# A change to a kernel

A Trainium2 kernel in raw Bass. Each change is traced through the code before it is run; then its result is given, and at the end why.

## The inputs

From the reference program:

~~~python
kernel_name = 'mk_seq_preln_d2_jaxref_r8_146b26'
~~~

The reference program's inputs, by name, type and shape:

~~~text
L0_attn_x: float32 [1, 2048, 128]
L0_attn_w_qkv: float32 [384, 128]
L0_attn_b_qkv: float32 [384]
L0_attn_w_proj: float32 [128, 128]
L0_attn_b_proj: float32 [128]
L0_ffn_w_gate: float32 [352, 128]
L0_ffn_w_up: float32 [352, 128]
L0_ffn_w_down: float32 [128, 352]
L1_attn_w_qkv: float32 [128, 3072]
L1_attn_w_out: float32 [1024, 128]
L1_attn_b_out: float32 [128]
L1_attn_logit_scale: float32 [16, 1, 1]
L1_ffn_ln1_w: float32 [128]
L1_ffn_ln2_w: float32 [128]
L1_ffn_Wq: float32 [128, 128]
L1_ffn_Wk: float32 [128, 32]
L1_ffn_Wv: float32 [128, 32]
L1_ffn_Wo: float32 [128, 128]
L1_ffn_Wr: float32 [128, 8]
L1_ffn_Wg: float32 [8, 128, 256]
L1_ffn_Wu: float32 [8, 128, 256]
L1_ffn_Wd: float32 [8, 256, 128]
~~~

## The kernel

This version passes the check below. Parts that the changes do not touch are left out, as marked.

~~~python
import concourse.bass as bass
from concourse import mybir
from contextlib import ExitStack
from functools import partial
import numpy as np
F32 = mybir.dt.float32
F16 = mybir.dt.float16
BF16 = mybir.dt.bfloat16
U32 = mybir.dt.uint32
ALU = mybir.AluOpType
ACT = mybir.ActivationFunctionType
AX = mybir.AxisListType
P = 128
TOK = 2048
NT = TOK // P
CH = 512
NC = TOK // CH
TPC = CH // P
C = 128
# ... lines 20 to 31 left out
RING = 4
class Chain:
    def __init__(self, eng, sem, base=0):
        self.eng, self.sem, self.base, self.n = eng, sem, base, 0
# ... lines 36 to 57 left out
    def sb(n, shape, dt=F32):
        return ctx.enter_context(nc.sbuf_tensor(name + n, shape, dt))
    sq = sb("sq", [P, NT, C])
    tot, mean, var, dev, rstd, t1, t2 = (sb(n, [P, NT]) for n in ("tot", "mean", "var", "dev", "rstd", "t1", "t2"))
    step = ctx.enter_context(nc.semaphore(name + "step"))
# ... lines 63 to 92 left out
        def sb(n, shape, dt=F32):
            return ctx.enter_context(nc.sbuf_tensor(name + n, shape, dt))
        centred, sq = sb("centred", [P, NT, C]), sb("sq", [P, NT, C])
        tot, mean, var, rstd, dev, t1, t2 = (sb(n, [P, NT]) for n in ("tot", "mean", "var", "rstd", "dev", "t1", "t2"))
        step, to_root, rooted, inv_ready, done, turned, cleared = (
            ctx.enter_context(nc.semaphore(name + n)) for n in (
                "step", "to_root", "rooted", "inv_ready", "done", "turned", "cleared"))
# ... lines 100 to 153 left out
def norm_stage(nc, M, name, src, dst, dstT, subtract_mean=True, weight=None, loads=(), loaded=None,
               clear=()):
    with ExitStack() as ctx:
        vector, scalar, done = norm_rows(nc, M, ctx, name, src, dst, subtract_mean)
        turned = ctx.enter_context(nc.semaphore(name + "turned"))
# ... lines 159 to 194 left out
def local_attention(nc, M, args, norm):
    NQ = 3 * Q4
    SC = float(HD) ** -0.5
    with ExitStack() as ctx:
        def sb(n, shape, dt=F32):
            return ctx.enter_context(nc.sbuf_tensor("la_" + n, shape, dt))
        def sem(n):
            return ctx.enter_context(nc.semaphore("la_" + n))
        wq, wk = sb("wq", [P, NG, NQ]), sb("wk", [P, NG, NQ])
        wv = sb("wv", [P, C])
        wo = sb("wo", [P, NG, C])
# ... lines 206 to 217 left out
        rden = sb("rden", [P, TPC * GH])
        rexp = sb("rexp", [P, TPC, GH, Q4])
        on = sb("on", [P, CH])
# ... lines 221 to 226 left out
        psS = [M.ps[:, n, :] for n in range(3)]
        psB, psO, psD = M.ps[0:Q4, 3, :], M.ps[:, 4, :], M.ps[:, 5, :]
        psM = [M.ps[:, 6 + b, :] for b in range(2)]
        psT = M.ps[:, 6:8, :].bitcast(F16).rearrange("p a b -> p (a b)")
        UNITS = [("q", c, c * CH, (c + 1) * CH) for c in range(NC)]
        UNITS += [("k", c, c * CH, min(PADK, (c + 1) * CH)) for c in range(NC + 1)]
        NU = len(UNITS)
# ... lines 234 to 236 left out
        NS = NC * GH
# ... lines 238 to 242 left out
        def wait(eng, sem, count):
            if count > 0:
                eng.wait_ge(sem, count)
# ... lines 246 to 278 left out
        def make_act(act, g, s):
            for n in range(NU):
                if UNIT_AT[n] == s:
                    kind, c, a, e = UNITS[n]
                    dst, bias, _ = unit(g, n)
                    m = g * (NU + NTOP) + n
                    act.wait_ge(proj, g * NU + n + 1)
                    if n == 0:
                        wait(act, chosen, g * GH)
                    nc.scalar.activation(dst[0:NQ, a:e], psM[m % 2][0:NQ, 0:e - a], ACT.Identity,
                                         bias=bias[:, g:g + 1]).then_inc(q_hi, 1)
            if s == COPY_AT:
                act.wait_ge(mt_turned, g + 1)
                for j in range(2):
                    nc.scalar.activation(q[g % 2][NQ:P, j, :], psT[j * Q4:(j + 1) * Q4, :], ACT.Copy).then_inc(shift_in, 1)
        def make_dve(dve, g, s):
            for n in range(NU):
                if UNIT_AT[n] == s:
                    kind, c, a, e = UNITS[n]
                    dst, bias, r = unit(g, n)
# ... lines 299 to 329 left out
        def score(pe, S):
            g, s = divmod(S, NS)
            c, j = divmod(s, GH)
            K, b = g * NC + c, g % 2
# ... lines 334 to 350 left out
        def values(pe, S):
            g, s = divmod(S, NS)
            c, j = divmod(s, GH)
            K = g * NC + c
# ... lines 355 to 395 left out
        def project_dve(dve, K):
# ... lines 397 to 399 left out
            xs = M.X[:, c * TPC:(c + 1) * TPC, :].rearrange("p t c -> p (t c)")
            nc.vector.tensor_tensor(xs, xs, psD, ALU.add).then_inc(y_added, 1)
        def copy_out(dve, K):
            dve.wait_ge(pv, GH * (K + 1))
            nc.vector.tensor_copy(o[:, K % 2, :], psO).then_inc(o_out, 1)
        STEPS, CHUNKS = NG * NS, NG * NC
        LAGS = (3, 4, 5)
        def late(eng, S, stages):
            for lag, stage in zip(LAGS, stages):
                K, j = divmod(S - lag, GH)
# ... lines 410 to 417 left out
        with nc.Block() as block:
# ... lines 419 to 445 left out
            def _(act):
# ... lines 447 to 449 left out
                for S in range(STEPS):
                    g, s = divmod(S, NS)
                    c, j = divmod(s, GH)
                    K = g * NC + c
# ... lines 454 to 499 left out
def quantize(link, nc, src, dst, scr, n, keep_next=False):
    nb = n // BLK
    u, b, top, inv = (s[:, 0:m] for s, m in zip(scr, (n, n, nb, nb)))
    def blocks(ap):
        return ap.rearrange("p (a i) -> p a i", i=BLK)
    link(nc.vector.tensor_reduce(top, blocks(src), AX.X, ALU.max, apply_absolute_value=True))
# ... lines 506 to 520 left out
def quantized_ffn(nc, M, args, norm):
    WN = 2 * 3 * P + FF
    with ExitStack() as ctx:
        def sb(n, shape, dt=F32):
            return ctx.enter_context(nc.sbuf_tensor("qf_" + n, shape, dt))
        def sem(n):
            return ctx.enter_context(nc.semaphore("qf_" + n))
# ... lines 528 to 546 left out
        def _(dve):
# ... lines 548 to 550 left out
            def rows(c):
# ... lines 552 to 570 left out
            def add(c):
                dve.wait_ge(y_full, c + 1)
                xs = M.X[:, c * TPC:(c + 1) * TPC, :].rearrange("p t c -> p (t c)")
                nc.vector.tensor_tensor(xs, xs, psY, ALU.add).then_inc(y_added, 1)
# ... lines 575 to 590 left out
        def _(act):
# ... lines 592 to 599 left out
            def activate(c, tiles):
                for n in (c * TPC + i for i in tiles):
# ... lines 602 to 604 left out
                    nc.scalar.activation(gate[:, n % 2, :], M.ps[:, 4 + 2 * (n % 2), 0:FF], ACT.Silu).then_inc(act_done, 1)
# ... lines 606 to 608 left out
            for c in range(NC):
                if c + 1 < NC:
                    activate(c + 1, FIRST)
                for m, (a, b) in enumerate(FP):
                    act.wait_ge(h_turned, c + 1)
                    if c >= 1:
                        act.wait_ge(y_full, c)
                    nc.scalar.activation(hqT[0:b - a, m, :], M.ps[0:b - a, m, :], ACT.Copy).then_inc(hT_in, 1)
# ... lines 617 to 621 left out
        def _(pe):
            pe.wait_ge(wq_ready, 1)
            for m in range(3):
                for i, (a, b) in enumerate(FP):
                    src = wq[:, 6 * P + a:6 * P + b] if m == 2 else wq[:, (3 * m + i) * P:(3 * m + i + 1) * P]
                    last = nc.tensor.transpose(M.ps[0:src.shape[1], m, i * P:(i + 1) * P], src, M.identF[:, :])
# ... lines 628 to 639 left out
            def gate_up(c, tiles):
                pe.wait_ge(xT_in, c + 1)
                for i in tiles:
# ... lines 643 to 645 left out
                    xs = xqT[:, c % 2, i * P:(i + 1) * P]
                    nc.tensor.matmul(M.ps[:, 4 + 2 * (n % 2), 0:FF], xs, wT[:, 0, 0:FF], start=True, stop=True).then_inc(gates, 1)
                    nc.tensor.matmul(M.ps[:, 5 + 2 * (n % 2), 0:FF], xs, wT[:, 1, 0:FF], start=True, stop=True).then_inc(ups, 1)
            def turn_hidden(c):
# ... lines 650 to 653 left out
                for m, (a, b) in enumerate(FP):
                    for i in range(TPC):
                        last = nc.tensor.transpose(M.ps[0:b - a, m, i * P:(i + 1) * P], hq[:, c % 2, i, a:b], M.identF[:, :])
                last.then_inc(h_turned, 1)
            def down(c):
                pe.wait_ge(hT_in, 3 * (c + 1))
                if c >= 1:
                    pe.wait_ge(y_added, c)
                for i in range(TPC):
                    for m, (a, b) in enumerate(FP):
                        last = nc.tensor.matmul(psY[:, i * P:(i + 1) * P], hqT[0:b - a, m, i * P:(i + 1) * P],
                                                wT[0:b - a, 2, m * P:(m + 1) * P], start=(m == 0), stop=(m == 2))
                last.then_inc(y_full, 1)
            turn_x(0)
            gate_up(0, range(TPC))
            turn_x(1)
            for c in range(NC):
                if c + 1 < NC:
                    gate_up(c + 1, FIRST)
                turn_hidden(c)
                if c + 1 < NC:
                    gate_up(c + 1, REST)
                down(c)
                if c + 2 < NC:
                    turn_x(c + 2)
DH = 64
NPAIR = NH // 2
LOG_100 = 4.605170185988092
W_UP = 256.0
K_UP, Q_UP = 256.0, 16.0
SAFE = 60.0
def cosine_attention(nc, M, args, norm):
    with ExitStack() as ctx:
        def sb(n, shape, dt=F32):
            return ctx.enter_context(nc.sbuf_tensor("ca_" + n, shape, dt))
        def sem(n):
            return ctx.enter_context(nc.semaphore("ca_" + n))
# ... lines 691 to 696 stand in the diff
        bo = sb("bo", [P, C])
        factor = sb("factor", [P, NH])
        f2 = sb("f2", [P, NH])
# ... lines 700 to 706 stand in the diff
        sq = sb("sq", [P, TPC, 4, DH])
        sums = sb("sums", [P, TPC, 4])
# ... lines 709 to 947 stand in the diff
        PARTS = (slice(0, W3), slice(W3, NPAIR * W3))
        splits = [(w_hi[:, PARTS[0]], w_lo[:, PARTS[0]], w[:, PARTS[0]], W_UP)]
# ... lines 950 to 964 stand in the diff
            nc.scalar.activation(factor[:, :], factor[:, :], ACT.Exp).then_inc(step, 1)
            act.wait_ge(w_in, 64)
            for hi, _, src, up in splits:
# ... lines 968 to 987 stand in the diff
            dve.wait_ge(step, 2)
            nc.vector.tensor_reduce(most[:, :], factor[:, :], AX.X, ALU.max).then_inc(step, 1)
            dve.wait_ge(step, 3)
            nc.vector.tensor_scalar(shift[:, :], most[:, :], -1.0, SAFE, ALU.mult, ALU.add).then_inc(step, 1)
            dve.wait_ge(step, 4)
            nc.vector.tensor_scalar(shift[:, :], shift[:, :], 0.0, None, ALU.min).then_inc(step, 1)
            dve.wait_ge(step, 5)
            nc.vector.scalar_tensor_tensor(out=f2[:, :], in0=factor[:, :], scalar=Q_UP ** 2, in1=factor[:, :], op0=ALU.mult,
                                           op1=ALU.mult).then_inc(step, 1)
            nc.vector.memset(over[:, :, :], 1.0 / K_UP ** 2).then_inc(step, 1)
            dve.wait_ge(step, 7)
            nc.vector.reciprocal(over[:, :, 0:2], f2[:, :].rearrange("p (n h) -> p n h", h=2)).then_inc(step, 1)
            dve.wait_ge(step, 8)
            for n, (hi, lo, src, up) in enumerate(splits):
                dve.wait_ge(hi_in, n + 1)
                nc.vector.scalar_tensor_tensor(out=lo, in0=src, scalar=up, in1=hi, op0=ALU.mult, op1=ALU.subtract
# ... lines 1004 to 1010 stand in the diff
    with ExitStack() as ctx:
        def sb(n, shape, dt=F32):
            return ctx.enter_context(nc.sbuf_tensor("gq_" + n, shape, dt))
        def sem(n):
            return ctx.enter_context(nc.semaphore("gq_" + n))
        wq = sb("wq", [P, NG, 2, NQ])
        wk = sb("wk", [P, 2, NQ])
        wv = sb("wv", [P, GH * HD])
        wo = sb("wo", [P, NG, C])
        cos, sin = sb("cos", [NQ, TOK]), sb("sin", [NQ, TOK])
        maskq = sb("maskq", [P, P], BF16)
        maskk = sb("maskk", [P, P], BF16)
        identB = sb("identB", [P, P], BF16)
        qall = sb("qall", [P, NG, TOK], F16)
        k = sb("k", [P, TOK], F16)
        v = sb("v", [P, NT, GH, Q4])
        q = [sb(f"q{b}", [P, GH, TOK], F16) for b in range(2)]
        part = sb("part", [P, GH, NT, NC])
        top16 = sb("top16", [P, NT, GH])
        mt = sb("mt", [P, NT, GH, Q4], F16)
        prob = sb("prob", [P, 4, 2, CH])
        o = sb("o", [P, 2, CH])
        rden = sb("rden", [P, TPC, GH])
        rexp = sb("rexp", [P, TPC, GH, Q4])
        on = sb("on", [P, CH])
        w_in, proj, qk_raw, turning, qk_rot, qk_hi, qk_lo, vproj, v_in = (
            sem(n) for n in "w_in proj qk_raw turning qk_rot qk_hi qk_lo vproj v_in".split())
# ... lines 1038 to 1040 left out
        def dst(n):
            kind, g, c = units[n]
            cs = slice(c * CH, (c + 1) * CH)
            return (k[0:NQ, cs], k[2 * Q4:NQ, cs], 2 * Q4) if kind == "k" else (qall[0:NQ, g, cs], qall[Q4:2 * Q4, g, cs], Q4)
# ... lines 1045 to 1048 left out
        loads = ((wk[:, :, :], "gq_wk"), (wq[:, :, :, :], "gq_wq"), (cos[:, :], "gq_cos"), (sin[:, :], "gq_sin"),
                 (wv[:, :], "gq_wv"), (wo[:, :, :], "gq_wo"), (maskq[:, :], "gq_maskq"), (maskk[:, :], "gq_maskk"),
                 (identB[:, :], "identB"), (k[NQ:P, :], "gq_krows"))
        norm(loads=[(dst, args[src]) for dst, src in loads], loaded=w_in,
# ... lines 1053 to 1055 left out
        def unit_pe(pe, n):
            kind, g, c = units[n]
# ... lines 1058 to 1060 left out
            for m in range(2):
                lhs = wk[:, m, :] if kind == "k" else wq[:, g, m, :]
                last = nc.tensor.matmul(M.ps[0:NQ, 2 * b + m, :], lhs, M.xT[:, EXT + c * CH:EXT + (c + 1) * CH],
                                        start=True, stop=True)
            last.then_inc(proj, 1)
        def unit_dve(dve, n):
            b, c = n % 2, units[n][2]
            cs = slice(c * CH, (c + 1) * CH)
# ... lines 1069 to 1071 left out
            nc.vector.tensor_tensor(raw[:, b, 0, :], M.ps[0:NQ, 2 * b, :], cos[:, cs], ALU.mult)
            nc.vector.tensor_tensor(raw[:, b, 1, :], M.ps[0:NQ, 2 * b + 1, :], sin[:, cs], ALU.mult).then_inc(qk_raw, 1)
        def unit_pool(pool, n):
            b, c = n % 2, units[n][2]
            cs = slice(c * CH, (c + 1) * CH)
# ... lines 1077 to 1079 left out
            if n >= NFIRST:
                for m, factor in enumerate((cos, sin)):
                    nc.gpsimd.tensor_tensor(raw[:, b, m, :], raw[:, b, m, :], factor[:, cs], ALU.mult).then_inc(turning, 1)
                pool.wait_ge(turning, 2 * (n - NFIRST + 1))
            nc.gpsimd.tensor_tensor(rot[:, b, :], raw[:, b, 0, :], raw[:, b, 1, :], ALU.add).then_inc(qk_rot, 1)
# ... lines 1085 to 1089 left out
        def raw_act(act, n):
# ... lines 1091 to 1093 left out
            nc.scalar.activation(raw[:, b, :, :], M.ps[0:NQ, 2 * b:2 * b + 2, :], ACT.Copy).then_inc(qk_raw, 1)
        def high_act(act, n):
            act.wait_ge(qk_rot, n + 1)
            nc.scalar.activation(dst(n)[0], rot[:, n % 2, :], ACT.Copy).then_inc(qk_hi, 1)
# ... lines 1098 to 1101 left out
        psS = [M.ps[:, 2 * b:2 * b + 2, :] for b in range(2)]
        psO, psD = M.ps[:, 4, :], M.ps[:, 5, :]
# ... lines 1104 to 1108 left out
        STEPS = [(c, kt, jp) for c in range(NC) for kt in range((c + 1) * TPC) for jp in range(2)]
        NS, NTOP = len(STEPS), len(TOPS)
# ... lines 1111 to 1118 left out
        def tops_pe(pe, n, b, units_of_step, alone=False):
# ... lines 1120 to 1141 left out
        def make_pe(pe, n, b, s, alone=False):
            tops_pe(pe, n, b, range(upto[s], upto[s + 1]), alone)
            turn_pe(pe, n, s)
        def make_dve(dve, n, b, s, alone=False):
# ... lines 1146 to 1169 left out
        def make_act(act, n, b, s, alone=False):
            if s == COPY_AT:
                act.wait_ge(mt_turned, n + 2)
                nc.scalar.activation(q[b][NQ:P, 0, :], psT[0:Q4, :], ACT.Copy).then_inc(shift_in, 1)
        def lo_q(c, kt):
            return max(0, kt * P - c * CH)
        def score(pe, n, b, s):
            c, kt, jp = STEPS[s]
            a = lo_q(c, kt)
            diag = kt >= c * TPC
            if s == 0:
                pe.wait_ge(shift_in, (n + 1) * GH + AHEAD)
            pe.wait_ge(probs, n * NS + s + 1)
            for jj in range(2):
                last = nc.tensor.matmul(psS[s % 2][:, jj, a:CH], k[:, kt * P:(kt + 1) * P],
                                        q[b][:, 2 * jp + jj, c * CH + a:(c + 1) * CH], start=True, stop=not diag)
                if diag:
                    last = nc.tensor.matmul(psS[s % 2][:, jj, a:a + P], identB[:, :], maskk[:, :], start=False, stop=True)
            last.then_inc(scores, 1)
        def values(pe, n, b, s):
            c, kt, jp = STEPS[s]
            a = lo_q(c, kt)
            pe.wait_ge(probs, n * NS + s + 3)
            if kt == 0 and jp == 0:
                pe.wait_ge(o_out, n * NC + c + 1 - 1 + AHEAD)
            for jj in range(2):
                j = 2 * jp + jj
                last = nc.tensor.matmul(psO[Q4 * j:Q4 * (j + 1), a:CH], v[:, kt, j, :], prob[:, s % 4, jj, a:CH],
                                        start=(kt == 0), stop=(kt == (c + 1) * TPC - 1))
            last.then_inc(pv, 1)
# ... lines 1200 to 1218 left out
        for s, (c, kt, jp) in enumerate(STEPS):
# ... lines 1220 to 1232 left out
        def attend_pe(pe, n, b, nxt):
# ... lines 1234 to 1254 left out
        def attend_act(act, n, b, nxt):
            for s, (c, kt, jp) in enumerate(STEPS):
                a = lo_q(c, kt)
                act.wait_ge(scores, n * NS + s + 1)
                act.wait_ge(pv, n * NS + s + 1)
                nc.scalar.activation(prob[:, s % 4, :, a:CH], psS[s % 2][:, :, a:CH], ACT.Exp, scale=SC).then_inc(probs, 1)
                if nxt is not None:
                    make_act(act, nxt, 1 - b, s)
        def copy_out(dve, n, c):
            dve.wait_ge(pv, n * NS + 4 + 2 * sum((m + 1) * TPC for m in range(c + 1)))
            nc.vector.tensor_copy(o[:, c % 2, :], psO).then_inc(o_out, 1)
        def finish_dve(dve, n, what, c):
# ... lines 1267 to 1275 left out
            if what == "project":
                dve.wait_ge(y_full, n * NC + c + 1)
                xs = M.xn[:, c * TPC:(c + 1) * TPC, :].rearrange("p t c -> p (t c)")
                nc.vector.tensor_tensor(xs, xs, psD, ALU.add).then_inc(y_added, 1)
        def attend_dve(dve, n, b, nxt):
            for s in range(NS):
                if nxt is not None:
                    make_dve(dve, nxt, 1 - b, s)
                if ends[s] is not None:
                    copy_out(dve, n, ends[s])
                for what, g, c in chunks_late(n, s):
                    finish_dve(dve, g, what, c)
            if nxt is None:
                for what, c in LAST:
                    finish_dve(dve, n, what, c)
# ... lines 1291 to 1298 left out
        with nc.Block() as block:
# ... lines 1300 to 1334 left out
            def _(dve):
                ahead = (shift_in, top_read, top_read, mt_turned, probs, probs, pv, pv, pv, pv, o_out, y_added)
# ... lines 1337 to 1347 left out
FE = 256
def mixture(nc, M, args, norm, out):
    with ExitStack() as ctx:
        def sb(n, shape, dt=F32):
            return ctx.enter_context(nc.sbuf_tensor("mx_" + n, shape, dt))
        def sem(n):
            return ctx.enter_context(nc.semaphore("mx_" + n))
        FT = FE // P
# ... lines 1356 to 1369 left out
        w_in = [sem(f"w_in{b}") for b in range(2)]
# ... lines 1371 to 1373 left out
        NU = NC * FT
# ... lines 1375 to 1380 left out
        def _(sp):
# ... lines 1382 to 1390 left out
            rows = out.rearrange("o (t p) c -> p (o t) c", p=P)
# ... lines 1392 to 1505 left out
            def weigh(e, c):
                dve.wait_ge(y_full, e * NC + c + 1)
                dve.wait_ge(added, e * NC + c + 1)
                V.tensor_tensor(weighed[:, :].rearrange("p (t c) -> p t c", c=C),
                                psY[c % 2].rearrange("p (t c) -> p t c", c=C),
                                spread(gates[:, bass.ds(e, 1), c * TPC:(c + 1) * TPC].rearrange("p a t -> p (a t)"), C),
                                ALU.mult).then_inc(y_read, 1)
                dve.wait_ge(y_read, e * NC + c + 3)
                ts = total[:, c * TPC:(c + 1) * TPC, :].rearrange("p t c -> p (t c)")
                ins = V.tensor_tensor(ts, ts, weighed[:, :], ALU.add)
                ins.then_inc(added, 1)
# ... lines 1517 to 1553 left out
        M = Memory()
        def sb(n, shape, dt=F32):
            return ctx.enter_context(nc.sbuf_tensor(n, shape, dt))
        M.X = sb("x", [P, NT, C])
        M.xn = sb("xn", [P, NT, C])
        M.hn = sb("hn", [P, NT, C])
        M.ln = sb("ln", [P, 2])
        M.den4 = sb("den4", [P, GH])
        M.xT = sb("xT", [P, NTV * P])
        M.identF = sb("identF", [P, P])
        M.identH = sb("identH", [P, P], F16)
        M.heads4 = sb("heads4", [P, GH])
        M.ps = ctx.enter_context(nc.psum_tensor("ps", [P, 8, CH], F32))
# ... lines 1567 to 1609 left out
    inv = (np.float32(1.0) / np.float32(10000.0) ** (np.arange(0, HD, 2, dtype=np.float32) / np.float32(HD))).astype(np.float32)
# ... lines 1611 to 1678 left out
~~~

## The check

Each version is built for the chip and then run in the instruction-level simulator with its race detector on. The run must end, and the outputs must be finite and agree with the reference within bounds. A version can fail by a data race, a semaphore race, a deadlock, NaN or inf, wrong values, a read of memory that it has not written, or a refusal by the build. The simulator fills memory that was never written with NaN and refuses most reads of bytes that still belong to an earlier tile. The race detector takes semaphore waits and drains, with what follows from them, as order. Queue order serves between TensorE's matmuls and transposes, except in the row-tile case below; on another engine it does not order a compute instruction's write after an earlier compute instruction's read, whatever the distance. It also counts as data races, when nothing orders them, two engines on one PSUM bank and 32-partition quadrant, reads included; two matmuls from different row tiles of one tiling mode into one bank and quadrant; and two Pool instructions in which different Q7 cores both read or both write the same 16 partitions, the cores being counted from each operand's start partition. A wait on an engine's compute instruction covers its earlier compute instructions. Most reads of SBUF or PSUM bytes last written under another tensor's name are refused, padding included.

## Change 1, to the kernel above

~~~diff
--- before.py
+++ after.py
@@ -691,6 +691,9 @@
         W3 = 3 * P
         KT = NT
         NSTEP = NC * KT
+        ND = NSTEP // 2
+        DPC = KT // 2
+        STEPS = NPAIR * NSTEP
         w_hi, w_lo = sb("w_hi", [P, NPAIR * W3], F16), sb("w_lo", [P, NPAIR * W3], F16)
         x_hi, x_lo = sb("x_hi", [P, TOK], F16), sb("x_lo", [P, TOK], F16)
         wo = sb("wo", [P, NPAIR * P])
@@ -700,7 +703,7 @@
         most = sb("most", [P, 1])
         shift = sb("shift", [P, 1])
         minus_half = sb("minus_half", [P, TPC * 4])
-        ones = sb("ones", [P, DH])
+        ones = sb("ones", [P, 2])
         qk = sb("qk", [P, NT, 4, DH])
         qkn = sb("qkn", [P, TPC, 4, DH])
         qk16 = sb("qk16", [P, 2, TPC, 4, 2, DH], F16)
@@ -709,239 +712,293 @@
         norm2 = sb("norm2", [P, TPC, 4])
         over = sb("over", [P, NPAIR, 4])
         rnorm = sb("rnorm", [P, TPC, 4])
-        qT = [sb(f"qT{b}", [P, 2, TOK], F16) for b in range(2)]
+        qhh = [sb(f"qhh{b}", [P, 2, TOK], F16) for b in range(2)]
+        qlo = [sb(f"qlo{b}", [P, TOK], F16) for b in range(2)]
         kT = [sb(f"kT{b}", [P, 2, TOK], F16) for b in range(2)]
-        kTs = [sb(f"kTs{b}", [P, 2, TOK], F16) for b in range(2)]
+        khi = [sb(f"khi{b}", [P, TOK], F16) for b in range(2)]
         v = [sb(f"v{b}", [P, KT, P]) for b in range(2)]
         prob = sb("prob", [P, RING, 2, CH])
         w = prob[:, :, :, :].rearrange("p r j n -> p (r j n)")[:, 0:NPAIR * W3]
         acc = sb("acc", [P, 2, 2, CH])
-        rec = sb("rec", [P, CH])
+        rden = sb("rden", [P, 2, 2, TPC])
         on = sb("on", [P, CH])
-        (w_in, step, ready, qkv, qk_in, v_in, squared, reduced, summed, rooted, normed, split_hi, split_lo, turned, t_in, t_swapped,
-         hi_in, lo_in, scores, probs, pv, added, den, inv, o_ready, y_full, y_added) = (sem(n) for n in (
-            "w_in step ready qkv qk_in v_in squared reduced summed rooted normed split_hi split_lo turned t_in t_swapped "
-            "hi_in lo_in scores probs pv added den inv o_ready y_full y_added").split())
+        yw = sb("yw", [P, 2, TPC, C])
+        (w_in, step, ready, qkv, qk_in, v_in, squared, reduced, summed, rooted, normed, split_hi, split_lo, turned, t_in, t_moved,
+         hi_in, lo_in, scores, probs, pv, added, den, rec_in, o_out, y_full, y_read, y_half, y_added) = (sem(n) for n in (
+            "w_in step ready qkv qk_in v_in squared reduced summed rooted normed split_hi split_lo turned t_in t_moved "
+            "hi_in lo_in scores probs pv added den rec_in o_out y_full y_read y_half y_added").split())
         psS = [M.ps[:, 2 * b:2 * b + 2, :] for b in range(2)]
         psO = [M.ps[:, 4 + b, :] for b in range(2)]
         psD = M.ps[:, 6, :]
         psP = M.ps[:, 7, :]
-        PERIOD, TURN, SUM_AT, SPLIT_AT, NU = 12, (4, 7), 6, 10, NC * 2
+        def wait(eng, sem, count):
+            if count > 0:
+                eng.wait_ge(sem, count)
+        PERIOD, TURN, SUM_AT, SPLIT_AT = 6, (4, 5), 4, 7
         PROJECT = {PERIOD * c + i: (c, i) for c in range(NC) for i in range(TPC)}
         TURNS = {PERIOD * (c + 1) + TURN[kind]: (c, kind) for c in range(NC) for kind in range(2)}
         SUMS = {PERIOD * c + SUM_AT: c for c in range(NC)}
         SPLITS = {PERIOD * c + SPLIT_AT: c for c in range(NC)}
+        NU = 2 * NC
+        def turned_before(n, D):
+            return n * NU + sum(d < D for d in TURNS)
+        def projected_before(n, D):
+            return n * NT + sum(d < D for d in PROJECT)
         def projected(t, alone):
             return M.ps[:, t % 4, :] if alone else psP
         def turned_bank(u, alone):
             bank = M.ps[:, 4 + u % 4, :] if alone else psP
             return bank.bitcast(F16).rearrange("p (j n) -> p j n", j=2)
-        def make_pe(pe, n, b, s, alone=False):
-            if s in PROJECT:
-                c, i = PROJECT[s]
+        def make_pe(pe, n, D, alone=False):
+            if D in PROJECT:
+                c, i = PROJECT[D]
                 t = c * TPC + i
-                if not alone:
-                    pe.wait_ge(qk_in, n * NT + t + 1)
-                    pe.wait_ge(v_in, n * NT + t + 1)
-                    if i == 0:
-                        pe.wait_ge(t_in, n * NU + max(c - 1, 0) * 2 + 1)
-                        pe.wait_ge(t_swapped, n * NC + max(c - 1, 0) + 1)
-                elif t >= 4:
-                    pe.wait_ge(qk_in, t - 2)
-                    pe.wait_ge(v_in, t - 2)
-                bank, ts, ws = projected(t, alone)[:, 0:W3], slice(t * P, (t + 1) * P), bass.ds(n * W3, W3)
+                if alone:
+                    wait(pe, qk_in, t - 3)
+                    wait(pe, v_in, t - 3)
+                else:
+                    pe.wait_ge(qk_in, n * NT + t)
+                    pe.wait_ge(v_in, n * NT + t)
+                    pe.wait_ge(t_in, turned_before(n, D))
+                    pe.wait_ge(t_moved, turned_before(n, D))
+                bank, ts, ws = projected(t, alone)[:, 0:W3], slice(t * P, (t + 1) * P), slice(n * W3, (n + 1) * W3)
                 nc.tensor.matmul(bank, x_hi[:, ts], w_hi[:, ws], start=True, stop=False)
                 nc.tensor.matmul(bank, x_hi[:, ts], w_lo[:, ws], start=False, stop=False)
                 nc.tensor.matmul(bank, x_lo[:, ts], w_hi[:, ws], start=False, stop=True).then_inc(qkv, 1)
-            if s in TURNS:
-                c, kind = TURNS[s]
-                pe.wait_ge(split_lo, n * NC + c + 2)
-                if not alone:
-                    if kind == 0:
-                        pe.wait_ge(qk_in, n * NT + min(c + 2, NC) * TPC + 1)
-                        pe.wait_ge(v_in, n * NT + min(c + 2, NC) * TPC + 1)
-                    else:
-                        pe.wait_ge(t_in, n * NU + 2 * c + 2)
-                elif c >= 2:
-                    pe.wait_ge(t_in, 2 * (c - 2) + kind + 2)
-                    pe.wait_ge(t_swapped, c - 2 + kind + 1)
+            if D in TURNS:
+                c, kind = TURNS[D]
+                u = 2 * c + kind
+                pe.wait_ge(split_lo, n * NC + c + 1)
+                if alone:
+                    wait(pe, t_in, u - 3)
+                    wait(pe, t_moved, u - 3)
+                else:
+                    pe.wait_ge(qk_in, projected_before(n, D))
+                    pe.wait_ge(v_in, projected_before(n, D))
+                    pe.wait_ge(t_in, n * NU + u)
+                    pe.wait_ge(t_moved, n * NU + u)
                 for j in range(2):
                     for i in range(TPC):
-                        last = nc.tensor.transpose(turned_bank(2 * c + kind, alone)[:, j, i * P:(i + 1) * P],
+                        last = nc.tensor.transpose(turned_bank(u, alone)[:, j, i * P:(i + 1) * P],
                                                    qk16[:, c % 2, i, 2 * kind + j, :, :].rearrange("p e d -> p (e d)"),
                                                    M.identH[:, :])
                 last.then_inc(turned, 1)
-        def make_act(act, n, b, s, alone=False):
-            if s in PROJECT:
-                t = PROJECT[s][0] * TPC + PROJECT[s][1]
+        def make_act(act, n, D, alone=False):
+            b = n % 2
+            if D in PROJECT:
+                t = PROJECT[D][0] * TPC + PROJECT[D][1]
                 bank = projected(t, alone)
                 act.wait_ge(qkv, n * NT + t + 1)
-                act.wait_ge(normed, n * NC + 1)
+                wait(act, normed, n * NC)
                 nc.scalar.activation(qk[:, t, :, :].rearrange("p a d -> p (a d)"), bank[:, 0:2 * P], ACT.Copy,
                                      scale=1.0 / W_UP).then_inc(qk_in, 1)
                 nc.scalar.activation(v[b][:, t, :], bank[:, 2 * P:W3], ACT.Copy, scale=1.0 / W_UP).then_inc(v_in, 1)
-            if s in SPLITS:
-                c = SPLITS[s]
-                act.wait_ge(normed, n * NC + c + 2)
-                act.wait_ge(turned, n * NU + 2 * c + 1)
+            if D in SPLITS:
+                c = SPLITS[D]
+                act.wait_ge(normed, n * NC + c + 1)
+                wait(act, turned, n * NU + 2 * c - 2)
                 nc.scalar.activation(qk16[:, c % 2, :, :, 0, :].rearrange("p t a d -> p (t a) d"),
                                      qkn[:, :, :, :].rearrange("p t a d -> p (t a) d"), ACT.Copy).then_inc(split_hi, 1)
-            if s in TURNS:
-                c, kind = TURNS[s]
-                act.wait_ge(turned, n * NU + 2 * c + kind + 4)
-                nc.scalar.activation((qT, kT)[kind][b][:, :, c * CH:(c + 1) * CH], turned_bank(2 * c + kind, alone),
-                                     ACT.Copy).then_inc(t_in, 1)
-        def make_dve(dve, n, b, s, alone=False):
-            if s in SUMS and alone:
-                c = SUMS[s]
+            if D in TURNS:
+                c, kind = TURNS[D]
+                cs = slice(c * CH, (c + 1) * CH)
+                act.wait_ge(turned, n * NU + 2 * c + kind + 1)
+                bank = turned_bank(2 * c + kind, alone)
+                if kind == 0:
+                    nc.scalar.activation(qhh[b][0:DH, :, cs], bank[0:DH, :, :], ACT.Copy).then_inc(t_in, 1)
+                else:
+                    nc.scalar.activation(kT[b][:, :, cs], bank, ACT.Copy).then_inc(t_in, 1)
+        def make_dve(dve, n, D, alone=False):
+            b = n % 2
+            if D in SUMS and alone:
+                c = SUMS[D]
                 ts = slice(c * TPC, (c + 1) * TPC)
-                dve.wait_ge(qk_in, (c + 1) * TPC + 1)
+                dve.wait_ge(qk_in, (c + 1) * TPC)
                 nc.vector.tensor_tensor(sq[:, :, :, :], qk[:, ts, :, :], qk[:, ts, :, :], ALU.mult).then_inc(squared, 1)
-            if s in SUMS:
-                dve.wait_ge(squared, n * NC + SUMS[s] + 1)
+            if D in SUMS:
+                c = SUMS[D]
+                dve.wait_ge(squared, n * NC + c + 1)
                 nc.vector.tensor_reduce(sums[:, :, :], sq[:, :, :, :], AX.X, ALU.add).then_inc(reduced, 1)
-                dve.wait_ge(reduced, n * NC + SUMS[s] + 1)
+                dve.wait_ge(reduced, n * NC + c + 1)
                 nc.vector.scalar_tensor_tensor(out=norm2[:, :, :], in0=sums[:, :, :], scalar=1e-24,
-                                               in1=over[:, bass.ds(n, 1), :].broadcast_to([P, TPC, 4]),
+                                               in1=over[:, n:n + 1, :].broadcast_to([P, TPC, 4]),
                                                op0=ALU.max, op1=ALU.mult).then_inc(summed, 1)
-            if s in SPLITS and alone:
-                c = SPLITS[s]
+            if D in SPLITS and alone:
+                c = SPLITS[D]
                 dve.wait_ge(rooted, c + 1)
-                dve.wait_ge(split_lo, c + 1)
+                wait(dve, split_lo, c)
                 scale_rows(nc.vector, c).then_inc(normed, 1)
-            if s in SPLITS:
-                c = SPLITS[s]
+            if D in SPLITS:
+                c = SPLITS[D]
                 dve.wait_ge(split_hi, n * NC + c + 1)
                 hi, lo = (qk16[:, c % 2, :, :, e, :].rearrange("p t a d -> p (t a) d") for e in range(2))
                 nc.vector.tensor_tensor(lo, qkn[:, :, :, :].rearrange("p t a d -> p (t a) d"), hi,
                                         ALU.subtract).then_inc(split_lo, 1)
-            if TURNS.get(s - 1, (0, 0))[1] == 1:
-                c, kind = TURNS[s - 1]
+            if D in TURNS:
+                c, kind = TURNS[D]
                 bank, cs = turned_bank(2 * c + kind, alone), slice(c * CH, (c + 1) * CH)
-                dve.wait_ge(t_in, n * NU + 2 * c + kind + 2)
-                nc.vector.tensor_copy(kTs[b][0:DH, :, cs], bank[DH:P, :, :])
-                nc.vector.tensor_copy(kTs[b][DH:P, :, cs], bank[0:DH, :, :]).then_inc(t_swapped, 1)
+                dve.wait_ge(t_in, n * NU + 2 * c + kind + 1)
+                if kind == 0:
+                    nc.vector.tensor_copy(qhh[b][DH:P, :, cs], bank[0:DH, :, :])
+                    nc.vector.tensor_copy(qlo[b][0:DH, cs], bank[DH:P, 0, :])
+                    nc.vector.tensor_copy(qlo[b][DH:P, cs], bank[DH:P, 1, :]).then_inc(t_moved, 1)
+                else:
+                    nc.vector.tensor_copy(khi[b][0:DH, cs], bank[0:DH, 0, :])
+                    nc.vector.tensor_copy(khi[b][DH:P, cs], bank[0:DH, 1, :]).then_inc(t_moved, 1)
         def scale_rows(engine, c):
             ta = TPC * 4
             return engine.tensor_tensor(qkn[:, :, :, :].rearrange("p t a d -> p (t a) d"),
                                         qk[:, c * TPC:(c + 1) * TPC, :, :].rearrange("p t a d -> p (t a) d"),
                                         rnorm[:, :, :].rearrange("p t a -> p (t a)").unsqueeze(2).broadcast_to([P, ta, DH]),
                                         ALU.mult)
-        def make_pool(pool, n, alone=False):
-            for c in range(NC):
-                ts = slice(c * TPC, (c + 1) * TPC)
-                if not alone:
-                    pool.wait_ge(qk_in, n * NT + (c + 1) * TPC + 1)
-                    pool.wait_ge(summed, n * NC + c + 1)
-                    nc.gpsimd.tensor_tensor(sq[:, :, :, :], qk[:, ts, :, :], qk[:, ts, :, :], ALU.mult).then_inc(squared, 1)
-                pool.wait_ge(summed, n * NC + c + 2)
-                pool.wait_ge(normed, n * NC + c + 1)
-                nc.gpsimd.tensor_tensor(rnorm[:, :, :], norm2[:, :, :], minus_half[:, :].rearrange("p (t a) -> p t a", a=4),
-                                        ALU.pow).then_inc(rooted, 1)
-                if not alone:
-                    pool.wait_ge(rooted, n * NC + c + 1)
-                    pool.wait_ge(split_lo, n * NC + c + 1)
-                    scale_rows(nc.gpsimd, c).then_inc(normed, 1)
-        def score(pe, n, b, s):
+        def make_pool(pool, n, c, alone=False):
+            K = n * NC + c
+            ts = slice(c * TPC, (c + 1) * TPC)
+            if not alone:
+                pool.wait_ge(qk_in, n * NT + (c + 1) * TPC)
+                wait(pool, summed, K)
+                nc.gpsimd.tensor_tensor(sq[:, :, :, :], qk[:, ts, :, :], qk[:, ts, :, :], ALU.mult).then_inc(squared, 1)
+            pool.wait_ge(summed, K + 1)
+            wait(pool, normed, K)
+            nc.gpsimd.tensor_tensor(rnorm[:, :, :], norm2[:, :, :], minus_half[:, :].rearrange("p (t a) -> p t a", a=4),
+                                    ALU.pow).then_inc(rooted, 1)
+            if not alone:
+                pool.wait_ge(rooted, K + 1)
+                wait(pool, split_lo, K)
+                scale_rows(nc.gpsimd, c).then_inc(normed, 1)
+        def where(G):
+            n, s = divmod(G, NSTEP)
             c, kt = divmod(s, KT)
-            pe.wait_ge(probs, n * NSTEP + s + 1)
-            if s == 0:
-                pe.wait_ge(t_in, n * NU + NU + 1)
-                pe.wait_ge(t_swapped, n * NC + NC + 1)
+            return n, c, kt, n * NC + c
+        def score_whole(pe, G):
+            n, c, kt, K = where(G)
+            b = n % 2
+            wait(pe, probs, G - 1)
+            if G % NSTEP == 0:
+                pe.wait_ge(t_in, (n + 1) * NU)
+                pe.wait_ge(t_moved, (n + 1) * NU)
             for j in range(2):
-                qs = qT[b][:, j, c * CH:(c + 1) * CH]
-                nc.tensor.matmul(psS[s % 2][:, j, :], kT[b][:, j, kt * P:(kt + 1) * P], qs, start=True, stop=False)
-                last = nc.tensor.matmul(psS[s % 2][:, j, :], kTs[b][:, j, kt * P:(kt + 1) * P], qs, start=False, stop=True)
+                nc.tensor.matmul(psS[G % 2][:, j, :], kT[b][:, j, kt * P:(kt + 1) * P], qhh[b][:, j, c * CH:(c + 1) * CH],
+                                 start=True, stop=False)
+        def score_rest(pe, G):
+            n, c, kt, K = where(G)
+            b = n % 2
+            for j in range(2):
+                rows = slice(j * DH, (j + 1) * DH)
+                last = nc.tensor.matmul(psS[G % 2][:, j, :], khi[b][rows, kt * P:(kt + 1) * P], qlo[b][rows, c * CH:(c + 1) * CH],
+                                        start=False, stop=True)
             last.then_inc(scores, 1)
-        def values(pe, n, b, s):
-            c, kt = divmod(s, KT)
-            pe.wait_ge(probs, n * NSTEP + s + 3)
+        def values(pe, G):
+            n, c, kt, K = where(G)
+            pe.wait_ge(probs, G + 1)
             if kt == 0:
-                pe.wait_ge(o_ready, n * NC + c + 1)
+                wait(pe, y_read, K - 1)
             for j in range(2):
-                last = nc.tensor.matmul(psO[c % 2][j * DH:(j + 1) * DH, :], v[b][:, kt, j * DH:(j + 1) * DH],
-                                        prob[:, s % RING, j, :], start=(kt == 0), stop=(kt == KT - 1))
+                last = nc.tensor.matmul(psO[c % 2][j * DH:(j + 1) * DH, :], v[n % 2][:, kt, j * DH:(j + 1) * DH],
+                                        prob[:, G % RING, j, :], start=(kt == 0), stop=(kt == KT - 1))
             last.then_inc(pv, 1)
-        def denominators(pe, n, c):
-            pe.wait_ge(added, n * NSTEP + (c + 1) * KT + RING)
-            pe.wait_ge(y_added, n * NC + c + 1)
+        def denominators(pe, K):
+            pe.wait_ge(added, (K + 1) * KT)
+            wait(pe, y_read, K)
             for j in range(2):
-                last = nc.tensor.matmul(psD[j * DH:(j + 1) * DH, :], ones[:, :], acc[:, c % 2, j, :], start=True, stop=True)
+                for i in range(TPC):
+                    x = 2 * (j * TPC + i)
+                    last = nc.tensor.matmul(psD[:, x:x + 2], acc[:, K % 2, j, i * P:(i + 1) * P], ones[:, :], start=True, stop=True)
             last.then_inc(den, 1)
-        def project(pe, n, c):
-            pe.wait_ge(o_ready, n * NC + c + 3)
+        def y_banks(K):
+            return M.ps[:, 4 + K % 2:7:2 - K % 2, :]
+        def project(pe, K):
+            n = K // NC
+            pe.wait_ge(o_out, K + 1)
+            pe.wait_ge(rec_in, K + 1)
             for i in range(TPC):
-                last = nc.tensor.matmul(psD[:, i * P:(i + 1) * P], on[:, i * P:(i + 1) * P], wo[:, bass.ds(n * P, P)],
-                                        start=True, stop=True)
+                for j in range(2):
+                    rows = slice(j * DH, (j + 1) * DH)
+                    last = nc.tensor.matmul(y_banks(K)[:, j, i * P:(i + 1) * P], on[rows, i * P:(i + 1) * P],
+                                            wo[rows, n * P:(n + 1) * P], start=True, stop=True)
             last.then_inc(y_full, 1)
-        DEN_AT, PROJ_AT = 2, 7
-        def attend_pe(pe, n, b, nxt, prev):
-            for s in range(NSTEP):
-                if s + 1 < NSTEP:
-                    score(pe, n, b, s + 1)
-                elif nxt is not None:
-                    score(pe, nxt, 1 - b, 0)
-                if nxt is not None:
-                    make_pe(pe, nxt, 1 - b, s)
-                values(pe, n, b, s)
-                c, kt = divmod(s, KT)
-                pair, chunk = (n, c - 1) if c else (prev, NC - 1)
-                if kt == DEN_AT and pair is not None:
-                    denominators(pe, pair, chunk)
-                if kt == PROJ_AT and pair is not None:
-                    project(pe, pair, chunk)
-            if nxt is None:
-                denominators(pe, n, NC - 1)
-                project(pe, n, NC - 1)
-        def attend_act(act, n, b, nxt, prev):
-            for s in range(NSTEP):
-                act.wait_ge(scores, n * NSTEP + s + 1)
-                act.wait_ge(pv, n * NSTEP + s + 1)
-                act.wait_ge(added, n * NSTEP + s + 1)
-                nc.scalar.activation(prob[:, s % RING, :, :], psS[s % 2], ACT.Exp, bias=shift[:, 0:1],
-                                     scale=1.0 / (K_UP * Q_UP)).then_inc(probs, 1)
-                if nxt is not None:
-                    make_act(act, nxt, 1 - b, s)
-        def finish(dve, n, c):
-            dve.wait_ge(den, n * NC + c + 1)
-            nc.vector.reciprocal(rec[:, :], psD).then_inc(inv, 1)
-            dve.wait_ge(inv, n * NC + c + 1)
-            dve.wait_ge(pv, n * NSTEP + (c + 1) * KT + RING)
-            nc.vector.tensor_tensor(on[:, :], psO[c % 2], rec[:, :], ALU.mult).then_inc(o_ready, 1)
-        def add(dve, n, c):
-            dve.wait_ge(y_full, n * NC + c + 1)
-            xs = M.X[:, c * TPC:(c + 1) * TPC, :].rearrange("p t c -> p (t c)")
-            nc.vector.tensor_tensor(xs, xs, psD, ALU.add).then_inc(y_added, 1)
-        def attend_dve(dve, n, b, nxt, prev):
-            for s in range(NSTEP):
-                c, kt = divmod(s, KT)
-                pair, chunk = (n, c - 1) if c else (prev, NC - 1)
-                a = acc[:, c % 2, :, :]
-                dve.wait_ge(probs, n * NSTEP + s + 3)
-                if kt == 0:
-                    nc.vector.tensor_copy(a, prob[:, s % RING, :, :]).then_inc(added, 1)
-                else:
-                    dve.wait_ge(added, n * NSTEP + s + RING)
-                    nc.vector.tensor_tensor(a, a, prob[:, s % RING, :, :], ALU.add).then_inc(added, 1)
-                if nxt is not None:
-                    make_dve(dve, nxt, 1 - b, s)
-                if kt == DEN_AT and pair is not None:
-                    finish(dve, pair, chunk)
-                if kt == PROJ_AT and pair is not None:
-                    add(dve, pair, chunk)
-            if nxt is None:
-                finish(dve, n, NC - 1)
-                add(dve, n, NC - 1)
-        def pairs(eng, make, attend, first=None):
-            for s in range(NSTEP):
-                make(eng, 0, 0, s, alone=True)
-            if first is not None:
-                first(eng, 0, 0, 0)
-            attend(eng, 0, 0, 1, None)
-            with eng.Fori(0, NPAIR // 2 - 1) as i:
-                attend(eng, 2 * i + 1, 1, 2 * i + 2, 2 * i)
-                attend(eng, 2 * i + 2, 0, 2 * i + 3, 2 * i + 1)
-            attend(eng, NPAIR - 1, 1, None, NPAIR - 2)
+        DEN_AT, PROJ_AT = 1, 3
+        def attend_pe(pe):
+            for G in range(0, STEPS, 2):
+                n, D = G // NSTEP, G % NSTEP // 2
+                if n + 1 < NPAIR:
+                    make_pe(pe, n + 1, D)
+                if G + 2 < STEPS:
+                    score_whole(pe, G + 2)
+                    score_whole(pe, G + 3)
+                    score_rest(pe, G + 2)
+                    score_rest(pe, G + 3)
+                values(pe, G)
+                values(pe, G + 1)
+                K = where(G)[3] - 1
+                if K >= 0 and D % DPC == DEN_AT:
+                    denominators(pe, K)
+                if K >= 0 and D % DPC == PROJ_AT:
+                    project(pe, K)
+            denominators(pe, NPAIR * NC - 1)
+            project(pe, NPAIR * NC - 1)
+        def exps(act, G):
+            act.wait_ge(scores, G + 1)
+            wait(act, pv, G - RING + 1)
+            wait(act, added, G - RING + 1)
+            nc.scalar.activation(prob[:, G % RING, :, :], psS[G % 2], ACT.Exp, bias=shift[:, 0:1],
+                                 scale=1.0 / (K_UP * Q_UP)).then_inc(probs, 1)
+        def copy_out(act, K):
+            act.wait_ge(pv, (K + 1) * KT)
+            wait(act, y_full, K)
+            nc.scalar.activation(on[:, :], psO[K % 2], ACT.Copy).then_inc(o_out, 1)
+        def attend_act(act):
+            for G in range(0, STEPS, 2):
+                n, D = G // NSTEP, G % NSTEP // 2
+                exps(act, G)
+                exps(act, G + 1)
+                K = where(G)[3] - 1
+                if K >= 0 and D % DPC == 0:
+                    copy_out(act, K)
+                if n + 1 < NPAIR:
+                    make_act(act, n + 1, D)
+            copy_out(act, NPAIR * NC - 1)
+        def invert(dve, K):
+            dve.wait_ge(den, K + 1)
+            nc.vector.reciprocal(rden[:, K % 2, :, :].rearrange("p j i -> p (j i)"), psD[:, 0:4 * TPC:2]).then_inc(rec_in, 1)
+        def weigh(dve, K):
+            dve.wait_ge(y_full, K + 1)
+            dve.wait_ge(rec_in, K + 1)
+            wait(dve, y_added, K)
+            nc.vector.tensor_tensor(yw[:, :, :, :].rearrange("p j i c -> p j i c"),
+                                    y_banks(K).rearrange("p j (i c) -> p j i c", c=C),
+                                    rden[:, K % 2, :, :].unsqueeze(3).broadcast_to([P, 2, TPC, C]),
+                                    ALU.mult).then_inc(y_read, 1)
+        def accumulate(dve, G):
+            n, c, kt, K = where(G)
+            a = acc[:, K % 2, :, :]
+            dve.wait_ge(probs, G + 1)
+            if kt == 0:
+                wait(dve, den, K - 1)
+                nc.vector.tensor_copy(a, prob[:, G % RING, :, :]).then_inc(added, 1)
+            else:
+                dve.wait_ge(added, G)
+                nc.vector.tensor_tensor(a, a, prob[:, G % RING, :, :], ALU.add).then_inc(added, 1)
+        def attend_dve(dve):
+            for G in range(0, STEPS, 2):
+                n, D = G // NSTEP, G % NSTEP // 2
+                accumulate(dve, G)
+                accumulate(dve, G + 1)
+                if n + 1 < NPAIR:
+                    make_dve(dve, n + 1, D)
+                K = where(G)[3] - 1
+                if K >= 0 and D % DPC == DEN_AT:
+                    invert(dve, K)
+                if K >= 0 and D % DPC == PROJ_AT:
+                    weigh(dve, K)
+            invert(dve, NPAIR * NC - 1)
+            weigh(dve, NPAIR * NC - 1)
+        def add_pool(pool, K):
+            pool.wait_ge(y_read, K + 1)
+            xs = M.X[:, K % NC * TPC:(K % NC + 1) * TPC, :]
+            nc.gpsimd.tensor_tensor(xs, xs, yw[:, 0, :, :], ALU.add).then_inc(y_half, 1)
+            pool.wait_ge(y_half, K + 1)
+            nc.gpsimd.tensor_tensor(xs, xs, yw[:, 1, :, :], ALU.add).then_inc(y_added, 1)
         loads = ((w, "ca_w"), (factor[:, :], "ca_ls"), (bo[:, :], "ca_bo"), (wo[:, :], "ca_wo"))
         norm(loads=[(dst, args[src]) for dst, src in loads], loaded=w_in)
         block = ctx.enter_context(nc.Block())
@@ -950,15 +1007,19 @@
         splits += [(x_hi[:, c * CH:(c + 1) * CH], x_lo[:, c * CH:(c + 1) * CH], M.xT[:, EXT + c * CH:EXT + (c + 1) * CH], 1.0)
                    for c in range(NC)]
         splits += [(w_hi[:, PARTS[1]], w_lo[:, PARTS[1]], w[:, PARTS[1]], W_UP)]
-        def first_score(pe, n, b, s):
-            pe.wait_ge(lo_in, len(splits))
-            score(pe, n, b, s)
         @block.tensor
         def _(pe):
             pe.wait_ge(w_in, 64)
             pe.wait_ge(ready, 1)
             pe.wait_ge(lo_in, 1 + NC)
-            pairs(pe, make_pe, attend_pe, first_score)
+            for D in range(ND):
+                make_pe(pe, 0, D, alone=True)
+            pe.wait_ge(lo_in, len(splits))
+            score_whole(pe, 0)
+            score_whole(pe, 1)
+            score_rest(pe, 0)
+            score_rest(pe, 1)
+            attend_pe(pe)
         @block.scalar
         def _(act):
             act.wait_ge(step, 1)
@@ -968,20 +1029,27 @@
                 nc.scalar.activation(hi, src, ACT.Copy, scale=up).then_inc(hi_in, 1)
             act.wait_ge(step, 8)
             act.wait_ge(lo_in, len(splits))
-            pairs(act, make_act, attend_act)
+            for D in range(ND):
+                make_act(act, 0, D, alone=True)
+            attend_act(act)
         @block.gpsimd
         def _(pool):
             pool.wait_ge(step, 8)
-            make_pool(pool, 0, alone=True)
-            with pool.Fori(1, NPAIR) as n:
-                make_pool(pool, n)
+            for c in range(NC):
+                make_pool(pool, 0, c, alone=True)
+            pool.wait_ge(ready, 2)
+            for n in range(NPAIR):
+                for c in range(NC):
+                    if n * NC + c >= 1 and c != 1:
+                        add_pool(pool, n * NC + c - 1)
+                    if n + 1 < NPAIR:
+                        make_pool(pool, n + 1, c)
+                    if c == 1:
+                        add_pool(pool, n * NC)
+            add_pool(pool, NPAIR * NC - 1)
         @block.vector
         def _(dve):
-            ahead = ((qk_in, v_in, t_in, t_swapped, summed, normed, split_lo, probs, probs, o_ready, o_ready, y_added)
-                     + (turned,) * 3 + (pv,) * RING + (added,) * RING)
-            for i, s in enumerate(ahead):
-                nc.vector.memset(minus_half[:, :], -0.5).then_inc(s, 1)
-                dve.wait_ge(s, ahead[:i + 1].count(s))
+            nc.vector.memset(minus_half[:, :], -0.5)
             nc.vector.memset(ones[:, :], 1.0).then_inc(ready, 1)
             dve.wait_ge(w_in, 64)
             nc.vector.tensor_scalar(factor[:, :], factor[:, :], LOG_100, None, ALU.min).then_inc(step, 1)
@@ -1004,7 +1072,9 @@
                                                ).then_inc(lo_in, 1)
             nc.vector.tensor_tensor(M.X[:, :, :], M.X[:, :, :], bo[:, :].unsqueeze(1).broadcast_to([P, NT, C]),
                                     ALU.add).then_inc(ready, 1)
-            pairs(dve, make_dve, attend_dve)
+            for D in range(ND):
+                make_dve(dve, 0, D, alone=True)
+            attend_dve(dve)
 def causal_attention(nc, M, args, norm):
     NQ = 3 * Q4
     SC = float(HD) ** -0.5
~~~

### Trace

1. Hunks in order.
 - Hunk 1 adds `ND`, `DPC` and `STEPS`.
 - Hunk 2 shrinks `ones` to [P, 2].
 - Hunk 3 replaces qT/kTs by qhh/qlo/khi and `rec` by `rden`. It adds `yw` and the semaphores t_moved, rec_in, o_out, y_read and y_half, and drops all primed counts. It sets PERIOD 6, TURN (4, 5), SUM_AT 4, SPLIT_AT 7 and rewrites every make_*, score, values, denominators, project, copy_out, weigh, accumulate and add_pool.
 - Hunk 4 unrolls the PE prologue.
 - Hunk 5 does the same for Act and rewrites the Pool loop, interleaving `add_pool` with `make_pool`.
 - Hunk 6 removes the `ahead` priming and unrolls DVE.

2. Constants: TOK 2048, CH 512, so NC = 4 and TPC = 4. KT = NT = 16, NSTEP = 64, ND = 32 and DPC = 8. PROJECT sits at D = 0-3, 6-9, 12-15, 18-21. SUMS sits at D = 4, 10, 16, 22 and SPLITS at 7, 13, 19, 25. TURNS sits at 10, 11, 16, 17, 22, 23, 28, 29. All are below 32. The only shared D values are SUMS with TURNS (10, 16, 22) and SPLITS with PROJECT (7, 13, 19). No PROJECT coincides with a TURN, so psP has one user per D.

3. Are the score banks protected? `wait(pe, probs, G - 1)` in score_whole: for G = 2 it needs probs 1, which is the exp of step 0, the last reader of psS[0]. G = 3 needs probs 2. The middle trip G = 40 needs 39, the exp of step 38. For G = 0 the wait on probs is skipped, but `pe.wait_ge(t_in, (n + 1) * NU)` and the t_moved wait need 8 each, and on Act t_in follows the projection copies out of banks 0-3. Those banks are free.

4. Row tiles. score_rest takes 64 rows for each j. j = 0 writes bank 2b and j = 1 writes bank 2b+1, so two row tiles never meet in one bank. project does likewise: `M.ps[:, 4 + K % 2:7:2 - K % 2, :]` gives banks 4 and 6 for even K and 5 and 6 for odd K, and j picks one of them. The whole-array matmuls into the same banks are another tiling mode. Nothing is found here.

5. Banks 4-6 over a chunk. copy_out(K) reads psO[K%2] after pv (K+1)*16. project(K) waits o_out K+1 and rec_in K+1, which covers the overwrites of that bank and of bank 6. values of chunk K+2 wait y_read K+1, which is weigh(K). denominators(K) wait y_read K, which is weigh(K-1). The denominator columns are x = 0, 2, ..., 14, and `psD[:, 0:4 * TPC:2]` reads those eight. These close.

6. qk16 reuse: split_hi of chunk c waits turned n*8+2c-2. With n = 1 and c = 0 that is 6, the turns of chunk 2 of pair 0, which uses the same half. With c = 1 it is 8. qk is rewritten only after normed n*4. minus_half has no increment of its own, but Pool waits step 8, and step 8 comes from a later DVE instruction. `ones` is covered by ready 1. `pool.wait_ge(ready, 2)` orders Pool's first update of M.X after DVE's bias add.

7. yw: weigh(K) waits `y_added` K, so add_pool(K-1) has read yw. add_pool(K) waits y_read K+1, and y_half orders its two adds. The Pool adds have all operands in SBUF. The data order is sound, which leaves the question whether Pool's program order matches DVE's.

8. Pool program after the prologue, n = 0:
 - c = 0: `n * NC + c >= 1` is false, so only make_pool(1, 0).
 - c = 1: `c != 1` is false, so make_pool(1, 1), then add_pool(0).
 - c = 2: add_pool(1), then make_pool(1, 2).
 - c = 3: add_pool(2), then make_pool(1, 3).

9. DVE program for n = 0. weigh(K) runs where D % 8 == 3, with K = D // 8 - 1: weigh(0) at D = 11, weigh(1) at D = 19, weigh(2) at D = 27. SUMS for pair 1 run at D = 4, 10, 16 and 22. Within one D, make_dve precedes weigh.

10. First trips together. The prologue leaves squared = 4. make_pool(1, 0) raises it to 5 and DVE at D = 4 needs 5. make_pool(1, 1) raises it to 6 and D = 10 needs 6. DVE then does weigh(0) at D = 11, so y_read = 1 and add_pool(0) passes. Up to here the two orders agree, and the late placement of add_pool at c = 1 is what makes them agree.

11. Chunk 2. Pool next runs add_pool(1): `pool.wait_ge(y_read, K + 1)` needs y_read 2. Only weigh increments y_read, and the second increment is weigh(1) at DVE D = 19. Before that, DVE meets D = 16: `dve.wait_ge(squared, n * NC + c + 1)` with n = 1, c = 2 needs squared 7. Could DVE produce that itself? No: its own square is under `if D in SUMS and alone`, and alone is False. The seventh increment is the `sq` product in make_pool(1, 2), which stands after add_pool(1) in Pool's queue. So DVE waits for Pool and Pool waits for DVE.

12. Can priming or another engine break the cycle? The `ahead` increments are gone, and nothing else printed increments y_read or squared. Both waits are blocking and in program order on their own queues. A second such cycle would follow at c = 3: add_pool(2) needs weigh(2) at D = 27, while SUMS at D = 22 needs make_pool(1, 3). At c = 0 of later pairs, weigh(4n-1) at D = 3 comes before SUMS at 4, so that placement is fine.

13. Does the run reach pair 1's work? NH is in lines left out, but the removed code attended a last pair NPAIR - 1 distinct from pair 0, so NPAIR is at least 2 and the `n + 1 < NPAIR` branches run for n = 0. PE up to there needs only t_in, t_moved, qk_in and probs, which arrive. Act's exps soon stop on `added` once DVE is stuck.

14. Weighing: the bank, buffer and row-tile checks closed, with the full-array to row-tile handover of step 4 the least certain of them. The Pool/DVE cycle at DVE D = 16 of pair 0 depends on no timing and occurs on every schedule. The forecast is a hang: DVE on squared 7, Pool on y_read 2.

Verdict before the run: it deadlocks (chance of passing: 3 in 100).

### Result

The version deadlocked.

~~~text
DeadlockException: Deadlock detected!
simulate(): machine quiescent with 48 timeline(s) still parked — deadlock:
  core 0 I-10587: parked on SemWait { wait: SyncWait { sync_type: semaphore, id: 170, ant_name: Some("ca_turned"), wait_mode: sem_ge_imm, wait_value: Some(12), wait_reg: None }, receive_overhead_ns: 8 }
  core 0 I-13202: parked on SemWait { wait: SyncWait { sync_type: semaphore, id: 183, ant_name: Some("ca_y_read"), wait_mode: sem_ge_imm, wait_value: Some(2), wait_reg: None }, receive_overhead_ns: 35 }
  core 0 I-13786: parked on SemWait { wait: SyncWait { sync_type: semaphore, id: 163, ant_name: Some("ca_squared"), wait_mode: sem_ge_imm, wait_value: Some(7), wait_reg: None }, receive_overhead_ns: 7 }
  core 0 I-15761: parked on SemWait { wait: SyncWait { sync_type: semaphore, id: 97, ant_name: Some("barrier_Pool_Activation_PE_DVE_SP_release"), wait_mode: sem_ge_imm, wait_value: Some(1), wait_reg: None }, receive_overhead_ns: 0 }
[cut]
~~~

## Trying a fix

Step 11 found this: `ca_y_read` 2 is Pool in add_pool(1), and `ca_squared` 7 is DVE at D = 16. `ca_turned` 12 is Act at D = 17, downstream. Pool must make chunks 2 and 3 before adding, which also mends step 12's second cycle.

~~~diff
--- before.py
+++ after.py
@@ -1041,10 +1041,10 @@
             for n in range(NPAIR):
                 for c in range(NC):
-                    if n * NC + c >= 1 and c != 1:
+                    if n >= 1 and c == 0:
                         add_pool(pool, n * NC + c - 1)
                     if n + 1 < NPAIR:
                         make_pool(pool, n + 1, c)
-                    if c == 1:
-                        add_pool(pool, n * NC)
+                    if c >= 1:
+                        add_pool(pool, n * NC + c - 1)
             add_pool(pool, NPAIR * NC - 1)
         @block.vector
~~~

Pool now follows DVE: squares for D = 4, 10, 16 and 22, with adds after the weighings at 11, 19 and 27; the add for D = 3 stays first in later pairs. Each chunk is still added once, and weigh(K) still finds `y_added` K. The waits and data order are unchanged. The remaining risk is a race or wrong values in work after D = 16 of pair 0, which the deadlock hid. Chance of passing: 88 in 100.

The patched version passed the check.

The run confirms that the cycle is gone and that the work it hid passes; the patched version was not run on a chip. The patch cures the fault and adds no wait. It gives up no part of the change: Pool still does both adds per chunk, each after the squares that DVE meets before that chunk's weighing. The mends for chunks 2 and 3 were not run apart. No other printed place needs mending.

## Why change 1 failed

The deciding rule, from the code: each engine's blocking waits stand in its own program order, so two engines hang when each waits for a post that the other issues only after its own wait. A post may come earlier than the wait that needs it. A chip would hang too, since every engine runs its own in-order stream and no other printed line posts those counts. The former kernel had no adds of M.X on Pool in this stage; DVE did them.

The trace in hindsight. Step 11 decided it; the places D = 16 and D = 19 follow from the code, as the message names no D. Step 1 misplaces one edit: the `ahead` priming is removed in hunk 5, together with the Act and Pool changes; nothing later rests on this. Step 13 has two false claims. "Act's exps soon stop on `added`": DVE finished accumulate(32) and accumulate(33), so added is 34, while the exps of D = 17 need 31 and 32; Act stops at `turned` 8 + 2 + 1 + 1 = 12, as printed. "PE up to there needs only t_in, t_moved, qk_in and probs": it also waits on v_in, split_lo, added, y_read, o_out and rec_in. That step also rested on NH, left out, through an inference from the removed code; the parked squared 7 confirms that pair 1 was being made. The second cycle of step 12, at c = 3, was never seen in a run; the patched version removes its order as well. The handover that step 4's bank check left least certain raised no error in the patched version's run.

To carry over. When a change moves work onto an engine that already feeds another stage, list the places of each wait and post in both engines' program order, chunk by chunk, and check that no post that one engine awaits stands behind a wait whose own post comes only after the first engine's wait. First trips that agree do not cover the later chunks when the two stages have different periods (here 6 and 8).
